# A change to a kernel

A Trainium2 kernel in raw Bass. Each change is traced through the code before it is run; then its result is given, and at the end why.

## The inputs

From the reference program:

~~~python
kernel_name = 'mk_early_fusion_d2_tok_img768_r4_c6d47e'
~~~

The reference program's inputs, by name, type and shape:

~~~text
x: float32 [32, 3, 96, 96]
txt: float32 [32, 32, 192]
L0_tok_ln_gamma: float32 [3840]
L0_tok_ln_beta: float32 [3840]
L0_tok_w: float32 [3840, 192]
L0_tok_b: float32 [192]
L0_attn_sp_w: float32 [16, 192]
L0_attn_sp_b: float32 [16]
L0_attn_in_w: float32 [576, 192]
L0_attn_in_b: float32 [576]
L0_attn_out_w: float32 [192, 192]
L0_attn_out_b: float32 [192]
L0_attn_qw: float32 []
L0_ffn_gate_weight: float32 [16, 192]
L0_ffn_Wg: float32 [16, 768, 192]
L0_ffn_Wu: float32 [16, 768, 192]
L0_ffn_Wd: float32 [16, 192, 768]
L0_ffn_Ws_g: float32 [384, 192]
L0_ffn_Ws_u: float32 [384, 192]
L0_ffn_Ws_d: float32 [192, 384]
L1_attn_W: float32 [4, 192, 192]
L1_attn_b: float32 [4, 192]
L1_attn_bn_gamma: float32 [4, 192]
L1_attn_bn_beta: float32 [4, 192]
L1_attn_bn_mean: float32 [4, 192]
L1_attn_bn_var: float32 [4, 192]
L1_ffn_P: float32 [8, 192, 16]
L1_ffn_C: float32 [8, 64, 16]
L1_ffn_W1: float32 [8, 64, 16, 32]
L1_ffn_b1: float32 [8, 64, 32]
L1_ffn_W2: float32 [8, 64, 32, 16]
L1_ffn_b2: float32 [8, 64, 16]
L1_ffn_G1: float32 [128, 64]
L1_ffn_g1b: float32 [64]
L1_ffn_G2: float32 [64, 192]
L1_ffn_g2b: float32 [192]
~~~

## The kernel

This version passes the check below. Parts that the changes do not touch are left out, as marked.

~~~python
from contextlib import ExitStack
import numpy as np
import concourse.bass as bass
from concourse import mybir
F32 = mybir.dt.float32
BF16 = mybir.dt.bfloat16
I32 = mybir.dt.int32
ALU = mybir.AluOpType
ACT = mybir.ActivationFunctionType
AX = mybir.AxisListType.X
ds = bass.ds
B, NI, NT, D = 32, 36, 32, 192
S = NI + NT
T = B * S
KD, DK = 2, 96
SL, NSL = 272, T // 272
BPS = SL // S
H, DH = 12, 16
HC = 3
PIX, PC, NPC = 960, 120, 8
PD = 3840
NPT, PSL, NPSL = B * NI, 288, 4
E, CAP, F, FS = 16, 272, 768, 384
SW = 91
ST = [SW, SW, CAP - 2 * SW]
FC, FSC = F // 128, FS // 128
SS, R, M, HH, G = 8, 16, 64, 32, 64
# ... lines 28 to 30 left out
BIG = 3.0e38
LN_EPS = 1e-5
def batches(ap):
    return ap.rearrange("p (b s) -> p b s", s=S)
def load_ahead(eng, dram, ahead, s_ahead):
    for name in ahead:
        eng.dma_start(ahead[name][:], dram[name]).then_inc(s_ahead, 16)
    eng.wait_ge(s_ahead, 16 * len(ahead))
def tokens_stage(nc, sb, ps, sem, dram, ahead, hT):
    with ExitStack() as st:
        x = sb(st, "x", [PC, NPC, NPT])
        w = sb(st, "w", [PC, NPC, 5, D])
        gam = sb(st, "gam", [PC, NPC, 5])
# ... lines 44 to 57 stand in the diff
        p_out = ps(st, "p_out", [DK, KD, 512])
# ... lines 59 to 65 stand in the diff
        def _(sp):
            sp.dma_start(gam[:], dram["gam"]).then_inc(s_small, 16)
            sp.dma_start(bet[:], dram["bet"]).then_inc(s_small, 16)
            sp.dma_start(tb[:], dram["tok_b"]).then_inc(s_small, 16)
            sp.dma_start(cnt[:], dram["cnt"]).then_inc(s_small, 16)
            sp.dma_start(w[:, 0:4], dram["tok_w"][:, 0:4]).then_inc(s_w, 16)
            sp.dma_start(x[:, 0:4], dram["pix"][:, 0:4]).then_inc(s_x, 16)
            sp.dma_start(hT[:], dram["h0"]).then_inc(s_h, 16)
            load_ahead(sp, dram, ahead, s_ahead)
# ... lines 75 to 103 stand in the diff
                    dve.wait_ge(s_gw, NPC * k)
                for c in range(NPC):
                    if k == 0:
                        dve.tensor_scalar(gw[:, c, :], w[:, c, k, :], gam[:, c, k:k + 1], None,
                                          ALU.mult).then_inc(s_gw, 1)
# ... lines 109 to 162 stand in the diff
        row_w = sb(st, name + "row_w", [DK, 2 * NSL - 1])
        spread = const["spread"]
        eps = sb(st, name + "eps", [NSL, 1])
        sq = sb(st, name + "sq", [DK, 2, KD, SL])
        sd = sb(st, name + "sd", [NSL, SL])
        rstd = sb(st, name + "rstd", [NSL, SL])
        p_mean = [ps(st, name + f"p_mean{j}", [DK, SL]) for j in range(2)]
        p_var = ps(st, name + "p_var", [NSL, SL])
        p_rstd = [ps(st, name + f"p_rstd{j}", [DK, SL]) for j in range(2)]
        s_c, s_mean, s_cen, s_sq, s_var = (sem(name + x) for x in ("c", "mean", "cen", "sq", "var"))
        s_sd, s_rstd, s_spr, s_xn = (sem(name + x) for x in ("sd", "rstd", "spr", "xn"))
# ... lines 174 to 180 left out
        def _(pool):
            pool.memset(mean_w[:], 1.0 / D).then_inc(s_c, 1)
            pool.memset(eps[:], LN_EPS).then_inc(s_c, 1)
            pool.memset(row_w[:], 0.0).then_inc(s_c, 1)
            pool.wait_ge(s_c, 3)
            pool.memset(row_w[:, NSL - 1:NSL], 1.0 / D).then_inc(s_c, 1)
        @block.scalar
        def _(act):
            for j in range(NSL):
                act.wait_ge(s_cen, j + 1)
                if j >= 2:
                    act.wait_ge(s_var, j - 1)
                act.activation(sq[:, j % 2], xn[:, :, cols[j]], ACT.Square).then_inc(s_sq, 1)
            act.wait_ge(s_c, 4)
            act.wait_ge(s_var, NSL)
            act.activation(sd[:], p_var[:], ACT.Sqrt, bias=eps[:]).then_inc(s_sd, 1)
        @block.vector
        def _(dve):
            for j in range(NSL):
                dve.wait_ge(s_mean, j + 1)
                dve.tensor_tensor(xn[:, :, cols[j]], hT[:, :, cols[j]],
                                  p_mean[j % 2][:].unsqueeze(1).broadcast_to([DK, KD, SL]),
                                  ALU.subtract).then_inc(s_cen, 1)
            dve.wait_ge(s_sd, 1)
            dve.reciprocal(rstd[:], sd[:]).then_inc(s_rstd, 1)
            for j in range(NSL):
                dve.wait_ge(s_spr, j + 1)
                dve.tensor_tensor(xn[:, :, cols[j]], xn[:, :, cols[j]],
                                  p_rstd[j % 2][:].unsqueeze(1).broadcast_to([DK, KD, SL]),
                                  ALU.mult).then_inc(s_xn, 1)
        @block.tensor
        def _(pe):
            def variance(j):
                pe.wait_ge(s_sq, j + 1)
                for k in range(KD):
                    mm = pe.matmul(p_var[:], row_w[:, NSL - 1 - j:2 * NSL - 1 - j], sq[:, j % 2, k],
                                   start=(j == 0 and k == 0), stop=(j == NSL - 1 and k == KD - 1))
                mm.then_inc(s_var, 1)
            pe.wait_ge(s_c, 4)
            for j in range(NSL):
                if j >= 2:
                    pe.wait_ge(s_cen, j - 1)
                for k in range(KD):
                    mm = pe.matmul(p_mean[j % 2][:], mean_w[:], hT[:, k, cols[j]],
                                   start=(k == 0), stop=(k == KD - 1))
                mm.then_inc(s_mean, 1)
                if j >= 1:
                    variance(j - 1)
            variance(NSL - 1)
            pe.wait_ge(s_rstd, 1)
            for j in range(NSL):
                if j >= 2:
                    pe.wait_ge(s_xn, j - 1)
                pe.matmul(p_rstd[j % 2][:], spread[:, j, :], rstd[:],
                          start=True, stop=True).then_inc(s_spr, 1)
def qstate_stage(nc, sb, ps, sem, dram, const, xn, state):
    N = 16
    with ExitStack() as st:
# ... lines 239 to 249 left out
        s_c, s_p, s_re, s_im, s_sq = (sem("qs_" + x) for x in ("c", "p", "re", "im", "sq"))
# ... lines 251 to 255 left out
        def _(pool):
            pool.memset(row_w[:], 0.0).then_inc(s_c, 1)
            pool.wait_ge(s_c, 1)
            pool.memset(row_w[:, NSL - 1:NSL], 1.0).then_inc(s_c, 1)
        @block.scalar
        def _(act):
            act.wait_ge(s_c, 2)
            for j in range(NSL):
                act.wait_ge(s_p, j + 1)
                act.activation(state[:, mine[j], 0], batches(p_a[j % 2][:]), ACT.Identity,
                               bias=bs[:, 0:1]).then_inc(s_re, 1)
                if j >= 2:
                    act.wait_ge(s_n, j - 1)
                act.activation(sq[:, j % 2], p_a[j % 2][:], ACT.Square,
                               bias=bs[:, 0:1]).then_inc(s_sq, 1)
            act.wait_ge(s_n, NSL)
            act.activation(nrm[:], p_n[:], ACT.Sqrt).then_inc(s_nrm, 1)
        @block.vector
        def _(dve):
            dve.wait_ge(s_c, 2)
            for j in range(NSL):
                dve.wait_ge(s_p, j + 1)
                dve.tensor_scalar(state[:, mine[j], 1], batches(p_b[j % 2][:]), bs[:, 1:2], bs[:, 2:3],
                                  ALU.add, ALU.mult).then_inc(s_im, 1)
            dve.wait_ge(s_nrm, 1)
            dve.tensor_scalar(inv[:], nrm[:], 1e-8, None, ALU.add).then_inc(s_inv, 1)
            dve.wait_ge(s_inv, 1)
            dve.reciprocal(inv[:], inv[:]).then_inc(s_inv, 1)
            dve.wait_ge(s_re, NSL)
            dve.wait_ge(s_im, NSL)
            for j in range(NSL):
                dve.wait_ge(s_spr, j + 1)
                for v in range(2):
                    dve.tensor_tensor(state[:, mine[j], v], state[:, mine[j], v], batches(p_s[j % 2][:]),
                                      ALU.mult).then_inc(s_q, 1)
        @block.tensor
        def _(pe):
            def squared_norm(j):
                pe.wait_ge(s_sq, j + 1)
                pe.matmul(p_n[:], row_w[:, NSL - 1 - j:2 * NSL - 1 - j], sq[:, j % 2],
                          start=(j == 0), stop=(j == NSL - 1)).then_inc(s_n, 1)
            pe.wait_ge(s_c, 2)
            for j in range(NSL):
                if j >= 2:
                    pe.wait_ge(s_sq, j - 1)
                    pe.wait_ge(s_im, j - 1)
                for p, v in ((p_a, 0), (p_b, 1)):
                    for k in range(KD):
                        mm = pe.matmul(p[j % 2][:], w[:, k, v, :], xn[:, k, cols[j]],
# ... lines 305 to 315 left out
def attention_stage(nc, sb, ps, sem, dram, const, hT, xn, state):
    GB = 2 * BPS
    NB = NSL // 2
    with ExitStack() as st:
# ... lines 320 to 329 left out
        xg = sb(st, "at_xg", [DK, 2, KD, SL])
        sg = sb(st, "at_sg", [16, 2, BPS, S])
# ... lines 332 to 334 left out
        xtok = [sb(st, f"at_xtok{j}", [S, D + 1]) for j in range(2)]
# ... lines 336 to 344 left out
        qout = [sb(st, f"at_qout{j}", [S, D]) for j in range(2)]
        ctxT = [sb(st, f"at_ctxT{j}", [128, HC, S]) for j in range(2)]
        p_s = ps(st, "at_p_s", [S, HC, 512])
        p_vx = ps(st, "at_p_vx", [S, 2, D])
# ... lines 349 to 356 left out
        p_q = p_co[0:S, HC * S:HC * S + D + 1]
        p_proj = [p_a[:, 0:SL], p_b[:, 0:SL]]
        p_out = p_a[0:DK, 0:KD * S].rearrange("p (k s) -> p k s", k=KD)
        n = lambda x: sem("at_" + x)
        s_c, s_gate = n("const"), n("gate")
        s_xg, s_sg = n("xg"), n("sg")
# ... lines 363 to 368 left out
        s_f, s_h = n("f"), n("h")
        block = st.enter_context(nc.Block())
        def late(i):
            return not isinstance(i, int) or i > 0
        def upcoming(b):
            x = [[0, 1], [2, 3], [4, 5], []][b % BPS]
# ... lines 375 to 380 stand in the diff
                pool.memset(xtok[j][:], 1.0).then_inc(s_c, 1)
                pool.memset(nmax[j][:], 0.0).then_inc(s_c, 1)
                pool.memset(kbd[j][:], 0.0).then_inc(s_c, 1)
                pool.memset(qbd[j][:], 0.0).then_inc(s_c, 1)
# ... lines 385 to 393 stand in the diff
                        pool.wait_ge(s_kbd, GB * i + b)
                        if b == 1:
                            pool.wait_ge(s_ov, GB * i + 1)
                            slice_copy(1, i)
                        else:
                            pool.wait_ge(s_ov, GB * i + BPS + 1)
                            slice_copy(0, i + 1)
                        pool.wait_ge(s_sg, 2 * i + 2 + b // BPS)
                    mine = slice((b % BPS) * S, (b % BPS + 1) * S)
                    if b % BPS == 0:
                        pool.wait_ge(s_qk, 12 * i + 6 * (b // BPS + 1))
                    if late(i) or b >= 2:
                        pool.wait_ge(s_s1, GB * i + b - 1)
                    pool.sem_inc(s_go, 1)
                    for r in range(4):
# ... lines 409 to 416 stand in the diff
        @block.scalar
        def _(act):
            def project(m, i, bank):
                g, v, c = m // 6 % 2, m // HC % 2, m % HC
                act.wait_ge(s_proj, 12 * i + m + 1)
                act.activation(qk[g][v][:, c, :], p_proj[bank], ACT.Identity, bias=b_qk[:, v, c:c + 1],
                               scale=0.25 if v == 0 else 1.0).then_inc(s_qk, 1)
            def step(b, i):
# ... lines 425 to 428 left out
                act.copy(xtok[j][:, 0:D], p_vx[:, 1, :]).then_inc(s_xtok, 1)
# ... lines 430 to 432 left out
                act.activation(fsq[:].rearrange("p v s -> p (v s)"), overlap, ACT.Square).then_inc(s_fsq, 1)
                act.wait_ge(s_s2, at)
                if late(i) or b >= 2:
                    act.wait_ge(s_pv, at - 2)
                act.activation(prob[j][:], scores, ACT.Exp).then_inc(s_prob, 1)
                ahead = upcoming(b)
                for m in ahead[:1]:
                    project(m, i, 1)
                act.wait_ge(s_fid, at)
# ... lines 442 to 448 stand in the diff
            act.mul(w_o[:], w_o[:], gate[:, 1:2]).then_inc(s_gate, 1)
            act.mul(b_o[:], b_o[:], gate[0:DK, 1:2]).then_inc(s_gate, 1)
            act.mul(b_qk[:, 0], b_qk[:, 0], 0.25).then_inc(s_gate, 1)
# ... lines 452 to 457 stand in the diff
                for b in range(GB):
                    step(b, i)
        @block.vector
        def _(dve):
            def maxima(b, i):
                dve.wait_ge(s_s1, GB * i + b + 1)
                dve.tensor_reduce(nmax[b % 2][:, :, :, DH], scores, AX, ALU.max, negate=True).then_inc(s_max, 1)
            def step(b, i):
# ... lines 466 to 470 left out
                for r in range(4):
                    rows = slice(32 * r, 32 * r + 32)
                    ins = dve.tensor_tensor(qbd[j][rows, :, r, :], maxT[rows], qk[g][0][rows, :, mine], ALU.add)
                ins.then_inc(s_qm, 1)
# ... lines 475 to 477 left out
                dve.tensor_tensor(vaug[j][:, :, 0:DH], p_vx[:, 0, :].rearrange("p (h d) -> p h d", h=H),
                                  b_v[:].rearrange("p (h d) -> p h d", h=H), ALU.add).then_inc(s_vaug, 1)
                dve.wait_ge(s_fsq, at)
                dve.tensor_tensor(fid[:], fsq[:, 0], fsq[:, 1], ALU.add).then_inc(s_fid, 1)
            def normalise(b, i):
                at, j = GB * i + b + 1, b % 2
                dve.wait_ge(s_pv, at)
                dve.reciprocal(rden[:], p_den[:]).then_inc(s_rden, 1)
                dve.wait_ge(s_q, at)
                dve.reciprocal(rq[:], p_q[:, D:D + 1]).then_inc(s_rq, 1)
# ... lines 488 to 490 left out
                dve.tensor_tensor(ctxT[j][:], p_ctx, rden[:], ALU.mult).then_inc(s_ctx, 1)
                dve.wait_ge(s_rq, at)
                dve.tensor_scalar(qout[j][:], p_q[:, 0:D], rq[:], None, ALU.mult).then_inc(s_qout, 1)
            def add(b, i):
                at = GB * i + b + 1
                dve.wait_ge(s_f, at)
                for k in range(KD):
                    hb = hT[:, k, ds(i * GB * S + b * S, S)]
# ... lines 499 to 505 stand in the diff
            dve.sem_inc(s_gate, 1)
            dve.wait_ge(s_gate, 7)
            dve.sem_inc(s_h, 1)
            def body(i):
                for b in range(GB):
                    maxima(b, i)
                    if late(i) or b >= 1:
                        dve.wait_ge(s_fexp, GB * i + b)
                    step(b, i)
                    if late(i) or b >= 2:
# ... lines 516 to 521 stand in the diff
            add(GB - 2, NB - 1)
            normalise(GB - 1, NB - 1)
            add(GB - 1, NB - 1)
        @block.tensor
        def _(pe):
            def project(m, i, bank):
                g, v, c = m // 6, m // HC % 2, m % HC
                for k in range(KD):
                    mm = pe.matmul(p_proj[bank], w_qk[:, k, v, c, :], xn[:, k, ds(i * 2 * SL + g * SL, SL)],
                                   start=(k == 0), stop=(k == KD - 1))
                mm.then_inc(s_proj, 1)
# ... lines 533 to 546 left out
            def local(b, i):
                at, g = GB * i + b + 1, b // BPS % 2
                mine = slice((b % BPS) * S, (b % BPS + 1) * S)
                if b % BPS == 0:
                    pe.wait_ge(s_xg, 2 * i + b // BPS + 1)
                    pe.wait_ge(s_sg, 2 * i + b // BPS + 1)
                if late(i) or b >= 1:
                    pe.wait_ge(s_vaug, at - 1)
                for k in range(KD):
                    mm = pe.matmul(p_vx[:, 0, :], xg[:, g, k, mine], w_v[:, k, :], start=(k == 0),
                                   stop=(k == KD - 1))
                for k in range(KD):
                    mm = pe.transpose(p_vx[:, 1, k * DK:(k + 1) * DK], xg[:, g, k, mine], ident[0:DK, 0:DK])
# ... lines 560 to 562 left out
                if late(i) or b >= 3:
                    pe.wait_ge(s_h, at - 2)
                pe.matmul(overlap, sg[:, g, b % BPS], state[:, ds(i * GB + b, 1)].rearrange("p b v s -> p (b v s)"),
# ... lines 566 to 597 left out
            def finish(b, i, last_overlap=None):
# ... lines 599 to 601 left out
                pe.wait_ge(s_fsq, last_overlap or at + 2)
                pe.wait_ge(s_h, at)
                for k in range(KD):
                    pe.matmul(p_out[:, k, :], qout[j][:, k * DK:(k + 1) * DK], ident_w[:],
                              start=True, stop=False)
                    for c in range(HC):
# ... lines 608 to 614 stand in the diff
                    first(b, i)
                    if late(i) or b >= 2:
                        finish(b - 2, i)
                    second(b, i)
                    if late(i) or b >= 1:
                        weigh(b - 1, i)
                    shifted_scores(b, i)
                    ahead = upcoming(b)
                    for m in ahead[:1]:
                        project(m, i, 1)
                    local(b + 1, i)
                    for m in ahead[1:]:
                        pe.wait_ge(s_qk, 12 * i + m)
                        project(m, i, 1)
            for m in range(6):
                if m >= 2:
                    pe.wait_ge(s_qk, m - 1)
                project(m, 0, m % 2)
# ... lines 633 to 638 stand in the diff
            finish(GB - 2, NB - 1, GB * NB)
            weigh(GB - 1, NB - 1)
            finish(GB - 1, NB - 1, GB * NB)
def route_stage(nc, sb, ps, sem, dram, const, xn, score, thr):
    with ExitStack() as st:
        w_r = const["w_r"]
# ... lines 645 to 656 left out
        sg = sb(st, "rt_sg", [128, FSC, SL])
        hid = sb(st, "rt_hid", [128, FSC, SL])
        yx = sb(st, "rt_yx", [S, 2, BPS, D])
        p_g = [ps(st, f"rt_p_g{j}", [128, SL]) for j in range(2)]
        p_u = [ps(st, f"rt_p_u{j}", [128, SL]) for j in range(2)]
        p_yx = [ps(st, f"rt_p_yx{j}", [S, 2, D]) for j in range(2)]
# ... lines 663 to 667 left out
        s_xs, s_gu, s_sg, s_hid, s_yxp, s_yx, s_st = (n("xs"), n("gu"), n("sg"), n("hid"), n("yxp"),
# ... lines 669 to 673 left out
        def _(sp):
            sp.sem_inc(s_st, 16)
            with sp.Fori(0, NSL) as i:
                sp.wait_ge(s_yx, BPS * (i + 1))
                sp.dma_start(y[:, ds(i, 1)].squeeze(1), yx[:, 0]).then_inc(s_st, 16)
                sp.dma_start(rows[:, ds(i, 1)].squeeze(1), yx[:, 1]).then_inc(s_st, 16)
            sp.wait_ge(s_st, 16 + 32 * NSL)
        @block.gpsimd
        def _(pool):
            pool.memset(thr[:], 0).then_inc(s_thr, 1)
            pool.sem_inc(s_yxp, BPS)
            with pool.Fori(0, NSL) as i:
                pool.wait_ge(s_yxp, BPS * (i + 1))
                pool.tensor_copy(xs[:], xn[:, :, ds(i * SL, SL)]).then_inc(s_xs, 1)
        @block.scalar
        def _(act):
            act.wait_ge(s_logit, 1)
            act.activation(score[:], p_r[:], ACT.Sigmoid).then_inc(s_score, 1)
            with act.Fori(0, NSL) as i:
                for c in range(FSC):
                    act.wait_ge(s_gu, FSC * i + c + 1)
                    act.wait_ge(s_hid, FSC * i + 1)
                    act.activation(sg[:, c, :], p_g[c % 2][:], ACT.Silu).then_inc(s_sg, 1)
# ... lines 697 to 701 left out
        def _(dve):
            dve.sem_inc(s_hid, 1)
            dve.wait_ge(s_score, 1)
            with dve.Fori(0, NSL) as i:
                for b in range(4):
                    at = 4 * i + b + 1
                    dve.wait_ge(s_thr, at)
                    dve.tensor_tensor(cand[:], thr[:], bit_i[:, ds(4 * i + b, 1)],
                                      ALU.bitwise_or).then_inc(s_cand, 1)
                    dve.wait_ge(s_cand, at)
                    dve.tensor_scalar(hit[:], score[:], cand[:].bitcast(F32), None, ALU.is_ge, ALU.add,
                                      accum_out=cnt[:]).then_inc(s_cnt, 1)
                    if b < FSC:
                        dve.wait_ge(s_sg, FSC * i + b + 1)
                        dve.tensor_tensor(hid[:, b, :], sg[:, b, :], p_u[b % 2][:],
                                          ALU.mult).then_inc(s_hid, 1)
                    dve.wait_ge(s_tot, at)
                    dve.tensor_scalar(keep[:], p_tot[:], CAP - 0.5, bit_f[:, ds(4 * i + b, 1)],
                                      ALU.is_ge, ALU.mult).then_inc(s_keep, 1)
# ... lines 721 to 723 left out
        def _(pe):
            for j in range(NSL):
                for k in range(KD):
                    mm = pe.matmul(p_r[:], w_r[:, k, 112 - 16 * j:240 - 16 * j],
                                   xn[:, k, j * SL:(j + 1) * SL], start=(j == 0 and k == 0),
# ... lines 729 to 733 left out
            with pe.Fori(0, NSL) as i:
                for c in range(FSC):
                    pe.wait_ge(s_hid, FSC * i + 1 + max(c - 1, 0))
                    for p, w in ((p_g, w_g), (p_u, w_u)):
                        for k in range(KD):
                            mm = pe.matmul(p[c % 2][:], w[:, k, c * 128:(c + 1) * 128],
                                           xn[:, k, ds(i * SL, SL)], start=(k == 0), stop=(k == KD - 1))
# ... lines 741 to 756 left out
def compact_stage(nc, sb, ps, sem, dram, const, score, thr, index, weight):
    NBT = T // S
    V = 5
    with ExitStack() as st:
# ... lines 761 to 779 left out
        part = [sb(st, f"cp_part{j}", [S, NBT, E], BF16) for j in range(3)]
# ... lines 781 to 792 left out
        s_c, s_d, s_cnt, s_p1, s_sel, s_p2, s_slot, s_pT = (n("const"), n("dve"), n("cnt"), n("p1"), n("sel"),
# ... lines 794 to 797 left out
        def _(pool):
            pool.memset(ones[:], 1.0).then_inc(s_c, 1)
            pool.memset(zero[:], 0.0).then_inc(s_c, 1)
        @block.vector
        def _(dve):
            done = [0]
            def step(ins):
                done[0] += 1
                ins.then_inc(s_d, 1)
                dve.wait_ge(s_d, done[0])
            dve.wait_ge(s_c, 2)
            t32 = thr[:].bitcast(F32)
            dve.tensor_scalar(above[:], score[:], t32, None, ALU.is_gt, ALU.add,
                              accum_out=cnt[:, 0:1]).then_inc(s_cnt, 1)
            dve.tensor_scalar(equal[:], score[:], t32, None, ALU.is_equal, ALU.add,
                              accum_out=cnt[:, 1:2]).then_inc(s_cnt, 1)
            dve.wait_ge(s_cnt, 2)
            step(dve.tensor_tensor_scan(run[:], ones[:], equal[:], 0.0, ALU.mult, ALU.add))
            dve.wait_ge(s_p1, 1)
            step(dve.tensor_scalar(room[:], p_cnt[:, 0:1], -1.0, float(CAP), ALU.mult, ALU.add))
            step(dve.tensor_tensor(room[:], room[:], p_off[:], ALU.subtract))
            step(dve.scalar_tensor_tensor(equal[:], run[:], room[:], equal[:], ALU.is_le, ALU.mult))
            dve.tensor_tensor(sel[:], above[:], equal[:], ALU.add).then_inc(s_sel, 1)
            dve.wait_ge(s_sel, 1)
            dve.tensor_tensor_scan(run[:], ones[:], sel[:], 0.0, ALU.mult, ALU.add).then_inc(s_sel, 1)
            dve.wait_ge(s_p2, 1)
            dve.wait_ge(s_sel, 2)
            step(dve.tensor_scalar(run[:], run[:], p_off[:], None, ALU.add))
            step(dve.tensor_tensor(run[:], run[:], sel[:], ALU.mult))
            dve.tensor_scalar(sel[:], run[:], -1.0, None, ALU.add).then_inc(s_slot, 1)
# ... lines 828 to 850 left out
            dve.sem_inc(s_use, 2)
# ... lines 852 to 867 left out
        def _(pe):
            pe.wait_ge(s_c, 2)
# ... lines 870 to 892 left out
def experts_stage(nc, sb, ps, sem, dram, const, ahead, index, weight):
    with ExitStack() as st:
# ... lines 895 to 901 left out
        sg = sb(st, "ex_sg", [128, 2, CAP])
# ... lines 903 to 909 left out
        s_got, s_w, s_mine = [n("got0"), n("got1")], [n("w0"), n("w1")], n("mine")
        s_xp, s_x, s_gu, s_sg, s_hid = n("xp"), n("x"), n("gu"), n("sg"), n("hid")
# ... lines 912 to 915 left out
        def _(sp):
            sp.sem_inc(s_yp, 6)
            with sp.Fori(0, E // 2) as i:
                for u in range(2):
                    sp.wait_ge(s_yp, 6 * i + 3 * (u + 1))
                    sp.dma_start(w_gu[u][:], dram["we_gu"][ds(2 * i + u, 1)].squeeze(0)).then_inc(s_w[u], 16)
                    sp.dma_start(w_d[u][:], dram["we_d"][ds(2 * i + u, 1)].squeeze(0)).then_inc(s_w[u], 16)
            load_ahead(sp, dram, ahead, s_ahead)
        @block.gpsimd
        def _(pool):
            pool.sem_inc(s_yo, 2)
# ... lines 927 to 936 left out
            for e in range(E):
                pool.wait_ge(s_y, e + 1)
                if e >= 1:
                    pool.wait_ge(s_add, 48 * e)
                    pool.sem_inc(s_yo, 1)
                for r in range(3):
                    pool.indirect_dma_start(
                        out=dram["y"], in_=yo[e % 2][0:ST[r], r, :], in_offset=None,
                        out_offset=bass.IndirectOffsetOnAxis(ap=index[0:ST[r], e, r:r + 1], axis=0),
                        bounds_check=T - 1, compute_op=ALU.add).then_inc(s_add, 16)
            pool.wait_ge(s_add, 48 * E)
        @block.scalar
        def _(act):
            act.sem_inc(s_x, 2 * KD)
            with act.Fori(0, E // 2) as i:
                def load(u):
# ... lines 953 to 955 left out
                    act.copy(mine[u][:], rows[:, ds(e, 1)].squeeze(1)).then_inc(s_mine, 1)
                    act.copy(wts[u][:], weight[:, ds(e, 1)].squeeze(1)).then_inc(s_mine, 1)
                def turn(u):
                    e = 2 * i + u
                    for k in range(KD):
                        act.wait_ge(s_xp, 3 * KD * e + 3 * (k + 1) + 1)
                        act.copy(xT[u][:, k, :], p_x[k][:]).then_inc(s_x, 1)
                load(0)
                for u in range(2):
                    e = 2 * i + u
                    turn(u)
                    for f in range(FC):
# ... lines 968 to 971 left out
                        act.activation(sg[:, f % 2, :], p_g[f % 2][:], ACT.Silu).then_inc(s_sg, 1)
        @block.vector
        def _(dve):
            dve.memset(rows[:, :, 2, :], 0.0).then_inc(s_blank, 1)
            dve.sem_inc(s_hid, 2)
            dve.sem_inc(s_free, 2)
            with dve.Fori(0, E // 2) as i:
                for u in range(2):
                    e = 2 * i + u
                    for f in range(FC):
                        dve.wait_ge(s_sg, FC * e + f + 1)
                        dve.tensor_tensor(hid[u][:, f, :], sg[:, f % 2, :], p_u[f % 2][:],
                                          ALU.mult).then_inc(s_hid, 1)
                    dve.wait_ge(s_yo, e + 1)
                    for r in range(3):
                        dve.wait_ge(s_yp, 3 * e + r + 7)
                        dve.tensor_scalar(yo[u][0:ST[r], r, :], p_y[r % 2][0:ST[r], :],
                                          wts[u][0:ST[r], r:r + 1], None, ALU.mult).then_inc(s_free, 1)
                    dve.wait_ge(s_free, 3 * e + 5)
                    dve.sem_inc(s_y, 1)
        @block.tensor
        def _(pe):
            pe.sem_inc(s_xp, 1)
            with pe.Fori(0, E // 2) as i:
                for u in range(2):
                    e = 2 * i + u
                    pe.wait_ge(s_mine, 4 * i + 2 * (u + 1))
                    for k in range(KD):
                        pe.wait_ge(s_x, KD * e + k + 3)
# ... lines 1001 to 1004 left out
                    pe.wait_ge(s_w[u], 32 * (i + 1))
                    pe.wait_ge(s_x, KD * e + 6)
# ... lines 1007 to 1020 left out
def merge_stage(nc, sb, ps, sem, dram, const, hT):
    NBT = T // S
    with ExitStack() as st:
# ... lines 1024 to 1027 left out
        s_in, s_now, s_p, s_h = (sem("mg_" + x) for x in ("in", "now", "p", "h"))
# ... lines 1029 to 1033 left out
        def _(act):
            act.wait_ge(s_in, 16)
            with act.Fori(0, NBT // 2) as i:
                for j in range(2):
                    act.wait_ge(s_p, 2 * i + j + 1)
                    act.copy(now[j][:], rows[:, ds(2 * i + j, 1)].squeeze(1)).then_inc(s_now, 1)
        @block.vector
        def _(dve):
            dve.sem_inc(s_h, 2)
            with dve.Fori(0, NBT // 2) as i:
                for j in range(2):
                    dve.wait_ge(s_p, 2 * i + j + 3)
                    hb = hT[:, :, ds(i * 2 * S + j * S, S)]
                    dve.tensor_tensor(hb, p_t[j][:], hb, ALU.add).then_inc(s_h, 1)
        @block.tensor
        def _(pe):
            pe.wait_ge(s_in, 16)
            pe.sem_inc(s_p, 2)
            with pe.Fori(0, NBT // 2) as i:
                for j in range(2):
                    pe.wait_ge(s_now, 2 * i + j + 1)
                    pe.wait_ge(s_h, 2 * i + j + 1)
# ... lines 1056 to 1058 left out
def spikes_stage(nc, sb, ps, sem, dram, const, hT, xn):
    with ExitStack() as st:
# ... lines 1061 to 1065 left out
        eps = sb(st, "sk_eps", [DK, 1])
        block_diag = const["block_diag"]
        xg = [sb(st, f"sk_xg{g}", [DK, KD, SL]) for g in range(2)]
# ... lines 1069 to 1079 left out
        s_c, s_sd, s_par, s_xg, s_qp, s_q, s_kvp, s_kv = (n("const"), n("sd"), n("par"), n("xg"), n("qp"),
                                                          n("q"), n("kvp"), n("kv"))
        s_ktp, s_kt, s_xap, s_xa, s_op, s_o, s_h = (n("ktp"), n("kt"), n("xap"), n("xa"), n("op"), n("o"),
                                                    n("h"))
        block = st.enter_context(nc.Block())
        GB = 2 * BPS
# ... lines 1086 to 1088 left out
        def _(pool):
            pool.memset(eps[:], 1e-5).then_inc(s_c, 1)
            with pool.Fori(0, NB) as i:
                for g in range(2):
                    hb = hT[:, :, ds(i * 2 * SL + g * SL, SL)]
                    pool.wait_ge(s_o, 2 * KD * i + KD * (g + 1))
                    pool.tensor_tensor(hb, hb, out[g][:], ALU.add).then_inc(s_h, 1)
# ... lines 1096 to 1230 left out
def lookup_stage(nc, sb, ps, sem, dram, const, xn, zmov, w1mov):
    QT = T // 4
    with ExitStack() as st:
# ... lines 1234 to 1263 left out
        s_zt, s_sp, s_sc, s_best, s_dif, s_ex, s_w = (n("zt"), n("sp"), n("sc"), n("best"), n("dif"),
# ... lines 1265 to 1268 left out
        s_out = [n(f"out{j}") for j in range(4)]
# ... lines 1270 to 1365 left out
        def _(dve):
# ... lines 1367 to 1382 left out
            def work(tiles, before):
                for j, at in tiles:
                    dve.wait_ge(s_sc, at)
                    dve.memset(gate[:, 2 * j:2 * j + 1], 0.0)
                    for s in range(SS):
                        ins = dve.max(best[j][:, s, :], sc[j][:, s, :])
# ... lines 1389 to 1393 left out
                for j, at in tiles:
                    dve.wait_ge(s_blank, at)
                    dve.memset(gate[:, 2 * j + 1:2 * j + 2], 0.0)
                    for s in range(SS):
                        ins = dve.match_replace(marked[j][:, s, :], best[j][:, s, :], sc[j][:, s, :], -BIG)
# ... lines 1399 to 1445 left out
def mixture_stage(nc, sb, ps, sem, dram, const, hT, zmov, w1mov, out):
    NC = SS * 16
    CG = 4
    with ExitStack() as st:
# ... lines 1450 to 1470 left out
        s_c, s_b, s_wt = n("const"), n("b"), [n(f"wt{s}") for s in range(SS)]
        s_ph, s_g, s_pw, s_hw, s_quad = n("ph"), n("g"), n("pw"), n("hw"), n("quad")
        s_comb, s_pg, s_gg, s_p2, s_res, s_out = (n("comb"), n("pg"), n("gg"), n("p2"), n("res"),
# ... lines 1474 to 1597 left out
def fusion_program(nc, dram, out):
    with ExitStack() as ctx:
        def sb(st, name, shape, dt=F32):
            return st.enter_context(nc.sbuf_tensor(name, shape, dt))
        def ps(st, name, shape, dt=F32):
            return st.enter_context(nc.psum_tensor(name, shape, dt))
        ids = []
        def sem(name):
            s = halves.enter_context(nc.semaphore(name))
            ids.append(s.num)
            return s
        hT = sb(ctx, "hT", [DK, KD, T])
        dram["rows"] = nc.dram_tensor("rows", (T, D), F32, kind="Internal").ap()
        dram["y"] = nc.dram_tensor("y", (T, D), F32, kind="Internal").ap()
        dram["wt"] = nc.dram_tensor("wt", (96, 2 * SS, T), BF16, kind="Internal").ap()
# ... lines 1613 to 1621 left out
        with ExitStack() as layer_0:
# ... lines 1623 to 1626 left out
            with ExitStack() as st:
                xn = sb(st, "xn1", [DK, KD, T + SL])
                state = sb(st, "state", [16, B + BPS, 2, S])
# ... lines 1630 to 1634 left out
            with ExitStack() as st:
                xn = sb(st, "xn2", [DK, KD, T])
# ... lines 1637 to 1641 left out
        with ExitStack() as st:
# ... lines 1643 to 1646 left out
            xn = sb(st, "xn3", [DK, KD, T])
            layernorm_stage(nc, sb, ps, sem, dram, const, hT, xn, "ln3_", spent)
            spikes_stage(nc, sb, ps, sem, dram, const, hT, xn)
        with ExitStack() as st:
            zmov, w1mov = sb(st, "zmov", [KZ, SS, T], BF16), sb(st, "w1mov", [KZ, SS, M * HH], BF16)
            with ExitStack() as look:
                xn = sb(look, "xn4", [DK, KD, T])
# ... lines 1654 to 1781 left out
~~~

## The check

Each version is built for the chip and then run in the instruction-level simulator with its race detector on. The run must end, and the outputs must be finite and agree with the reference within bounds. A version can fail by a data race, a semaphore race, a deadlock, NaN or inf, wrong values, a read of memory that it has not written, or a refusal by the build. The simulator fills memory that was never written with NaN and refuses most reads of bytes that still belong to an earlier tile. The race detector takes semaphore waits and drains, with what follows from them, as order. Queue order serves between TensorE's matmuls and transposes, except in the row-tile case below; on another engine it does not order a compute instruction's write after an earlier compute instruction's read, whatever the distance. It also counts as data races, when nothing orders them, two engines on one PSUM bank and 32-partition quadrant, reads included; two matmuls from different row tiles of one tiling mode into one bank and quadrant; and two Pool instructions in which different Q7 cores both read or both write the same 16 partitions, the cores being counted from each operand's start partition. A wait on an engine's compute instruction covers its earlier compute instructions. Most reads of SBUF or PSUM bytes last written under another tensor's name are refused, padding included.

## Change 1, to the kernel above

~~~diff
--- before.py
+++ after.py
@@ -44,14 +44,16 @@
         bet = sb(st, "bet", [PC, NPC, 5])
         cnt = sb(st, "cnt", [PC, NPC, PC])
         gw = sb(st, "gw", [PC, NPC, D])
-        xc = sb(st, "xc", [PC, NPC, PSL])
+        bw = sb(st, "bw", [PC, NPC, D])
+        bpart = sb(st, "bpart", [PC, NPC, D])
+        one = sb(st, "one", [PC, 1])
+        xc = [sb(st, f"xc{j}", [PC, NPC, PSL]) for j in range(2)]
         xsq = sb(st, "xsq", [PC, NPC, PSL])
         tb = sb(st, "tb", [DK, KD])
         bias = sb(st, "bias", [DK, KD])
         eps = sb(st, "eps", [DK, 1])
         sd = sb(st, "sd", [DK, PSL])
         rstd = sb(st, "rstd", [DK, PSL])
-        tmp = sb(st, "tmp", [DK, KD, PSL])
         p_bias = ps(st, "p_bias", [DK, KD])
         p_mean = ps(st, "p_mean", [PC, PSL])
         p_var = ps(st, "p_var", [DK, PSL])
@@ -59,7 +61,7 @@
         s_small, s_w, s_x, s_h = sem("t_small"), sem("t_w"), sem("t_x"), sem("t_h")
         s_gw, s_biasp, s_bias = sem("t_gw"), sem("t_biasp"), sem("t_bias")
         s_mean, s_xc, s_sq, s_var, s_sd = sem("t_mean"), sem("t_xc"), sem("t_sq"), sem("t_var"), sem("t_sd")
-        s_rstd, s_out, s_tmp, s_done = sem("t_rstd"), sem("t_out"), sem("t_tmp"), sem("t_done")
+        s_rstd, s_out, s_done, s_bw = sem("t_rstd"), sem("t_out"), sem("t_done"), sem("t_bw")
         s_ahead = sem("t_ahead")
         block = st.enter_context(nc.Block())
         @block.sync
@@ -75,29 +77,43 @@
         @block.gpsimd
         def _(pool):
             pool.memset(eps[:], LN_EPS).then_inc(s_small, 1)
+            pool.memset(one[:], 1.0).then_inc(s_small, 1)
+            pool.wait_ge(s_small, 66)
+            pool.wait_ge(s_w, 32)
+            for k in range(5):
+                part = bw if k == 0 else bpart
+                if k > 1:
+                    pool.wait_ge(s_bw, 2 * k - 1)
+                for c in range(NPC):
+                    ins = pool.tensor_scalar(part[:, c, :], w[:, c, k, :], bet[:, c, k:k + 1], None, ALU.mult)
+                ins.then_inc(s_bw, 1)
+                if k:
+                    pool.wait_ge(s_bw, 2 * k)
+                    pool.tensor_tensor(bw[:], bw[:], bpart[:], ALU.add).then_inc(s_bw, 1)
         @block.scalar
         def _(act):
             act.dma_start(w[:, 4:8], dram["tok_w"][:, 4:8]).then_inc(s_w, 16)
             act.dma_start(x[:, 4:8], dram["pix"][:, 4:8]).then_inc(s_x, 16)
-            act.wait_ge(s_small, 65)
+            act.wait_ge(s_small, 66)
+            act.sem_inc(s_sq, 1)
+            act.sem_inc(s_rstd, 1)
+            def variance(i, u):
+                act.wait_ge(s_xc, i + 1)
+                act.activation(xsq[:], xc[u][:], ACT.Square).then_inc(s_sq, 1)
+                act.wait_ge(s_var, i + 1)
+                act.wait_ge(s_rstd, i + 1)
+                act.activation(sd[:], p_var[:], ACT.Sqrt, bias=eps[:]).then_inc(s_sd, 1)
+            with act.Fori(0, NPSL // 2) as i:
+                for u in range(2):
+                    variance(2 * i + u, u)
             act.wait_ge(s_bias, 1)
-            act.wait_ge(s_h, 16)
-            act.sem_inc(s_sq, 1)
-            act.sem_inc(s_done, 1)
-            with act.Fori(0, NPSL) as i:
-                act.wait_ge(s_xc, i + 1)
-                act.activation(xsq[:], xc[:], ACT.Square).then_inc(s_sq, 1)
-                act.wait_ge(s_var, i + 1)
-                act.activation(sd[:], p_var[:], ACT.Sqrt, bias=eps[:]).then_inc(s_sd, 1)
-                act.wait_ge(s_tmp, i + 1)
-                for k in range(KD):
-                    act.activation(
-                        batches(hT[:, k, :])[:, ds(i * 8, 8), 0:NI],
-                        tmp[:, k, :].rearrange("p (b s) -> p b s", s=NI),
-                        ACT.Identity, bias=bias[:, k:k + 1]).then_inc(s_done, 1)
+            act.wait_ge(s_done, NPSL + 1)
+            for k in range(KD):
+                act.activation(batches(hT[:, k, :])[:, :, 0:NI], batches(hT[:, k, :])[:, :, 0:NI],
+                               ACT.Identity, bias=bias[:, k:k + 1])
         @block.vector
         def _(dve):
-            dve.wait_ge(s_small, 65)
+            dve.wait_ge(s_small, 66)
             dve.wait_ge(s_w, 32)
             for k in range(5):
                 if k:
@@ -109,54 +125,80 @@
                     else:
                         dve.scalar_tensor_tensor(gw[:, c, :], w[:, c, k, :], gam[:, c, k:k + 1],
                                                  gw[:, c, :], ALU.mult, ALU.add).then_inc(s_gw, 1)
+            dve.wait_ge(s_x, 32)
+            dve.wait_ge(s_h, 16)
+            dve.sem_inc(s_done, 1)
+            dve.sem_inc(s_out, 1)
+            def centre(i, u):
+                dve.wait_ge(s_mean, i + 1)
+                dve.tensor_tensor(xc[u][:], x[:, :, ds(i * PSL, PSL)],
+                                  p_mean[:].unsqueeze(1).broadcast_to([PC, NPC, PSL]),
+                                  ALU.subtract).then_inc(s_xc, 1)
+            def scale(i):
+                dve.wait_ge(s_done, i + 1)
+                dve.wait_ge(s_sd, i + 1)
+                dve.reciprocal(rstd[:], sd[:]).then_inc(s_rstd, 1)
+                dve.wait_ge(s_rstd, i + 2)
+                dve.wait_ge(s_out, i + 2)
+                for k in range(KD):
+                    ins = dve.tensor_tensor(batches(hT[:, k, :])[:, ds(i * 8, 8), 0:NI],
+                                            p_out[:, k, 0:PSL].rearrange("p (b s) -> p b s", s=NI),
+                                            rstd[:].rearrange("p (b s) -> p b s", s=NI), ALU.mult)
+                ins.then_inc(s_done, 1)
+            centre(0, 0)
+            centre(1, 1)
+            scale(0)
+            with dve.Fori(1, NPSL // 2) as i:
+                centre(2 * i, 0)
+                scale(2 * i - 1)
+                centre(2 * i + 1, 1)
+                scale(2 * i)
+            scale(NPSL - 1)
             dve.wait_ge(s_biasp, 1)
             dve.tensor_tensor(bias[:], p_bias[:], tb[:], ALU.add).then_inc(s_bias, 1)
-            dve.wait_ge(s_x, 32)
-            with dve.Fori(0, NPSL) as i:
-                dve.wait_ge(s_mean, i + 1)
-                dve.wait_ge(s_out, i + 1)
-                dve.wait_ge(s_sq, i + 1)
-                dve.tensor_tensor(xc[:], x[:, :, ds(i * PSL, PSL)],
-                                  p_mean[:].unsqueeze(1).broadcast_to([PC, NPC, PSL]),
-                                  ALU.subtract).then_inc(s_xc, 1)
-                dve.wait_ge(s_sd, i + 1)
-                dve.reciprocal(rstd[:], sd[:]).then_inc(s_rstd, 1)
-                dve.wait_ge(s_rstd, i + 1)
-                dve.wait_ge(s_out, i + 2)
-                dve.wait_ge(s_done, 2 * i + 1)
-                dve.tensor_tensor(tmp[:], p_out[:, :, 0:PSL],
-                                  rstd[:].unsqueeze(1).broadcast_to([DK, KD, PSL]),
-                                  ALU.mult).then_inc(s_tmp, 1)
         @block.tensor
         def _(pe):
-            pe.wait_ge(s_small, 65)
-            pe.wait_ge(s_w, 32)
-            for k in range(KD):
-                for c in range(NPC):
-                    for j in range(5):
-                        mm = pe.matmul(p_bias[:, k:k + 1], w[:, c, j, k * DK:(k + 1) * DK],
-                                       bet[:, c, j:j + 1], start=(c == 0 and j == 0),
-                                       stop=(c == NPC - 1 and j == 4))
-            mm.then_inc(s_biasp, 1)
-            pe.sem_inc(s_out, 1)
-            pe.wait_ge(s_gw, 5 * NPC)
+            pe.wait_ge(s_small, 66)
             pe.wait_ge(s_x, 32)
-            with pe.Fori(0, NPSL) as i:
+            def mean(i):
                 for c in range(NPC):
                     mm = pe.matmul(p_mean[:], cnt[:, c, :], x[:, c, ds(i * PSL, PSL)],
                                    start=(c == 0), stop=(c == NPC - 1))
                 mm.then_inc(s_mean, 1)
-                pe.wait_ge(s_xc, i + 1)
+            def project(i, u):
+                pe.wait_ge(s_done, i + 1)
                 for k in range(KD):
                     for c in range(NPC):
                         mm = pe.matmul(p_out[:, k, 0:PSL], gw[:, c, k * DK:(k + 1) * DK],
-                                       xc[:, c, :], start=(c == 0), stop=(c == NPC - 1))
+                                       xc[u][:, c, :], start=(c == 0), stop=(c == NPC - 1))
                 mm.then_inc(s_out, 1)
+            def variance(i):
                 pe.wait_ge(s_sq, i + 2)
                 for c in range(NPC):
                     mm = pe.matmul(p_var[:], cnt[:, c, 0:DK], xsq[:, c, :],
                                    start=(c == 0), stop=(c == NPC - 1))
                 mm.then_inc(s_var, 1)
+            mean(0)
+            pe.wait_ge(s_gw, 5 * NPC)
+            pe.wait_ge(s_xc, 1)
+            mean(1)
+            variance(0)
+            project(0, 0)
+            with pe.Fori(1, NPSL // 2) as i:
+                for u in range(2):
+                    pe.wait_ge(s_xc, 2 * i + u)
+                    mean(2 * i + u)
+                    variance(2 * i + u - 1)
+                    project(2 * i + u - 1, 1 - u)
+            pe.wait_ge(s_xc, NPSL)
+            variance(NPSL - 1)
+            project(NPSL - 1, 1)
+            pe.wait_ge(s_bw, 9)
+            for k in range(KD):
+                for c in range(NPC):
+                    mm = pe.matmul(p_bias[:, k:k + 1], bw[:, c, k * DK:(k + 1) * DK], one[:],
+                                   start=(c == 0), stop=(c == NPC - 1))
+            mm.then_inc(s_biasp, 1)
 def layernorm_stage(nc, sb, ps, sem, dram, const, hT, xn, name, spent=None):
     with ExitStack() as st:
         mean_w = sb(st, name + "mean_w", [DK, DK])
@@ -375,6 +417,10 @@
             return [6 * (b // BPS + 1) + m for m in x]
         @block.gpsimd
         def _(pool):
+            def slice_copy(g, i):
+                pool.tensor_copy(xg[:, g], xn[:, :, ds(i * 2 * SL + g * SL, SL)]).then_inc(s_xg, 1)
+                pool.tensor_copy(sg[:, g], state[:, ds(i * GB + g * BPS, BPS), 0, :]).then_inc(s_sg, 1)
+            slice_copy(0, 0)
             pool.memset(ones[:], 1.0).then_inc(s_c, 1)
             for j in range(2):
                 pool.memset(vaug[j][:], 0.0).then_inc(s_c, 1)
@@ -385,9 +431,7 @@
             pool.memset(xn[:, :, T:T + SL], 0.0).then_inc(s_c, 1)
             pool.memset(state[:, B:B + BPS], 0.0).then_inc(s_c, 1)
             pool.wait_ge(s_c, 13)
-            def slice_copy(g, i):
-                pool.tensor_copy(xg[:, g], xn[:, :, ds(i * 2 * SL + g * SL, SL)]).then_inc(s_xg, 1)
-                pool.tensor_copy(sg[:, g], state[:, ds(i * GB + g * BPS, BPS), 0, :]).then_inc(s_sg, 1)
+            pool.wait_ge(s_sg, 1)
             def body(i):
                 for b in range(GB):
                     if b in (1, BPS + 1):
@@ -409,8 +453,6 @@
                         rows = slice(32 * r, 32 * r + 32)
                         ins = pool.tensor_copy(kbd[b % 2][rows, :, r, :], qk[b // BPS][1][rows, :, mine])
                     ins.then_inc(s_kbd, 1)
-            slice_copy(0, 0)
-            pool.wait_ge(s_sg, 1)
             body(0)
             with pool.Fori(1, NB) as i:
                 body(i)
@@ -442,7 +484,6 @@
                 act.activation(fexp[j][:], fid[:], ACT.Exp).then_inc(s_fexp, 1)
                 for m in ahead[1:]:
                     project(m, i, 1)
-            act.wait_ge(s_c, 13)
             act.activation(gate[:, 0:1], qw[:], ACT.Sigmoid).then_inc(s_gate, 1)
             act.wait_ge(s_gate, 3)
             act.mul(ident_w[:], ident[0:S, 0:S], gate[0:S, 0:1]).then_inc(s_gate, 1)
@@ -452,6 +493,7 @@
             act.wait_ge(s_gate, 7)
             for m in range(6):
                 project(m, 0, m % 2)
+            act.wait_ge(s_c, 13)
             for b in range(GB):
                 step(b, 0)
             with act.Fori(1, NB) as i:
@@ -499,7 +541,6 @@
                     ins = dve.scalar_tensor_tensor(hb, p_out[:, k, :], b_o[:, k:k + 1], hb,
                                                    ALU.add, ALU.add)
                 ins.then_inc(s_h, 1)
-            dve.wait_ge(s_c, 13)
             dve.wait_ge(s_gate, 1)
             dve.tensor_scalar(gate[:, 1:2], gate[:, 0:1], -1.0, 1.0, ALU.mult, ALU.add).then_inc(s_gate, 1)
             dve.wait_ge(s_gate, 2)
@@ -516,6 +557,7 @@
                         add(b - 2, i)
                     if late(i) or b >= 1:
                         normalise(b - 1, i)
+            dve.wait_ge(s_c, 13)
             body(0)
             with dve.Fori(1, NB) as i:
                 body(i)
@@ -608,7 +650,6 @@
                         mm = pe.matmul(p_out[:, k, :], w_o[:, c, k * DK:(k + 1) * DK], ctxT[j][:, c, :],
                                        start=False, stop=(c == HC - 1))
                 mm.then_inc(s_f, 1)
-            pe.wait_ge(s_c, 13)
             pe.sem_inc(s_ov, 1)
             def body(i):
                 for b in range(GB):
@@ -633,6 +674,7 @@
             pe.wait_ge(s_qk, 5)
             local(0, 0)
             pe.wait_ge(s_gate, 7)
+            pe.wait_ge(s_c, 13)
             body(0)
             with pe.Fori(1, NB) as i:
                 body(i)
~~~

### Trace

1. Hunks in order.
- Tensors: `bw`, `bpart`, `one` are new, `xc` becomes two tiles, and `tmp` goes.
- Semaphores: `s_tmp` out, `s_bw` in.
- Pool: new `one` memset and a `bw` accumulation over k = 0..4.
- ACT: threshold 66, `variance`, then a final in-place bias pass on `hT`.
- DVE: `centre` and `scale` are software-pipelined, and `bias` moves last.
- PE: `mean`, `variance`, `project` are pipelined, and `p_bias` moves last, made from `bw` and `one`.
- Attention, Pool: `slice_copy(0, 0)` moves ahead of the memsets.
- Attention, ACT, DVE, PE: `wait_ge(s_c, 13)` moves later.

2. Constants: T = 2176, PSL = 288 = 8·36, NPSL = 4, NPC = 8, KD = 2. `s_small` gets four DMAs of 16 plus two memsets, which is 66. All four engines wait for 66, the whole total, so no partial mix can meet it.

3. Pool, `s_bw`. k=0 writes `bw`, giving 1. k=1 writes `bpart` (2), waits 2, adds (3). k=2 waits 3 before rewriting `bpart` (4), waits 4, adds (5). k=3 ends at 7, k=4 at 9. Each read-after-write and each rewrite of `bpart` has its wait; the increment on the last c covers the earlier seven. PE waits 9. All operands are SBUF, start at partition 0 and have 120 partitions, so each Q7 core stays on its own rows. Pool may not touch PSUM, and here it does not.

4. Does the bias keep its value? Before: sum over c, j of w·bet. Now `bw` = sum over j of w·bet, and the matmul with `one` sums partitions and c. The same quantity results. `one` is written before `s_small` 66. The group k=1 starts after k=0 is complete in the bank, so clearing the bits loses no partial sum.

5. PE against DVE on `p_mean`. `mean(0)`; wait `s_xc` 1; `mean(1)`; in the loop (i=1 only) wait 2, `mean(2)`, wait 3, `mean(3)`. `centre(i)` waits `s_mean` i+1 and gives `s_xc` i+1. Each rewrite follows the read of the previous mean, so the bank has one user at a time.

6. Is `xc[u]` overwritten too early? `centre(2, 0)` follows `scale(0)`, which waited `s_out` 2 and `s_sd` 1. `s_out` holds the DVE seed 1 plus `project(0)`; `s_sd` 1 is Sqrt(0), later on ACT than Square(0). Both readers of `xc[0]` are done. `centre(3, 1)` follows `scale(1)`, with `s_out` 3 and `s_sd` 2: both readers of `xc[1]` are done. The projects use xc[0], xc[1] (1-u with u=0), xc[0], xc[1]: parity right.

7. `xsq` and `p_var`. Square(i+1) on ACT follows `wait_ge(s_var, i + 1)`, so PE has read `xsq`. `variance(i+1)` on PE waits `s_sq` i+3: the seed plus Square(i+1), which comes after Sqrt(i) on ACT. So Sqrt(i)'s read of `p_var` is over before PE writes the bank again.

8. `sd` and `rstd`. Sqrt(i) waits `s_rstd` i+1: seed plus i reciprocals, so reciprocal(i-1) has read `sd`. Could a DVE increment stand in for the ACT seed? Reciprocal(0) needs `s_sd` 1, after the seed in ACT's stream, so it cannot. On DVE, queue order would not protect the rewrite of `rstd`, but `dve.wait_ge(s_done, i + 1)` stands before the reciprocal, and `s_done` i+1 is the seed plus i finished scales. Its read waits `s_rstd` i+2. Closed in both directions.

9. `p_out`. `project(i)` waits `s_done` i+1, `scale(i)` waits `s_out` i+2. For i=0: seed 1, then `s_out` becomes 2 after the project. For i=3: project waits 4 (seed and scales 0..2), scale waits 5 (seed and four projects). No later project can supply a missing count, as it would need the scale first.

10. Deadlock walk. DVE: gw to 40, seeds, centre 0 and 1, scale 0. PE: mean 0, `s_gw` 40, `s_xc` 1, mean 1, variance 0, project 0. ACT: Square 0, Sqrt 0. Scale 0 is free to run. Loop trip i=1: PE wait 2, mean 2; DVE centre 2; PE variance 1, project 1 (`s_done` 2); DVE scale 1; PE wait 3, mean 3; DVE centre 3; variance 2, project 2; scale 2. Tail: `s_xc` 4, variance 3, project 3, scale 3, then `p_bias`, `bias`, ACT. ACT waits `s_bias` only after its four variances, so no cycle forms.

11. `hT`. The DMA of h0 is ordered by DVE's `wait_ge(s_h, 16)` before the scales. Slice indices i·8, with (2i-1)·8 = 8 and 2i·8 = 16 at i=1, then 24: all 32 batches are covered. ACT waits `s_done` 5 and `s_bias` 1, then adds the bias over [96, 32, 36] in place. Output and input patterns are identical, and each k is touched once. Text columns 36:68 stay untouched.

12. PSUM sharing. `p_bias` is now written while ACT or DVE may still be at work on slice 3. `p_var` (1152 bytes) cannot share a 2 KiB bank with both `p_bias` and `p_mean`, and `p_out` fills two whole banks. `p_mean`'s last reader, centre 3, is behind `s_xc` 4. The old code already let Sqrt(i) run beside mean(i+1), so those two are in different banks.

13. Space: +12288 (`bw`, `bpart`) +9216 (`xc`) -2304 (`tmp`) +4 bytes. The printed token tiles with `hT` come to about 137.5 KB of roughly 208 KiB; the size of `ahead` is left out, so the total cannot be formed.

14. Attention, Pool. `slice_copy(0, 0)` reads xn columns 0:272 and state batches 0:4, finished by earlier stages. The memsets touch xn columns 2176:2448 and state 32:36: disjoint per k. `s_sg` 1 is still waited before `body(0)`.

15. What runs before `s_c` 13 now? The printed memsets are `ones`, `vaug`, `xtok`, `nmax`, `kbd`, `qbd`, and the xn and state padding. ACT: gate, muls, `project` into `qk`. DVE: gate arithmetic and seeds. PE: six projections of xn columns 0:272, and `local(0, 0)` on `xg`, `w_v`, `ident`, `sg`, state batch 0, behind `s_xg` 1 and `s_sg` 1. None of these is a memset target. PE's xn reads beside the Pool padding memset are interleaved over k but share no byte; layernorm's DVE write and ACT read of neighbouring columns have the same form. Lines 560-562 of `local` are not shown.

16. Do first uses still wait? ACT's `copy(xtok...)` lies in `step`, after its `s_c` 13. DVE's `nmax`, `qbd`, `vaug` writes lie in `body(0)`, after its wait. PE waits before `body(0)`; Pool waits before copying into `kbd`. `s_ov`'s seed stays first in PE's stream. `s_gate` still runs 1, 2, 3, then four muls to 7, and needs nothing from `s_c`.

17. Weighing: no fault was found. The riskiest new access is DVE's rewrite of `xc[0]` in `centre(2 * i, 0)`, closed by `dve.wait_ge(s_out, i + 2)` and `dve.wait_ge(s_sd, i + 1)` in the preceding scale. What is left is the unseen space total and the Pool `tensor_scalar` with a pointer scalar, on which the Trainium skill states no bar. The forecast is a pass.

Verdict before the run: it passes the check (chance of passing: 88 in 100).

### Result

The version passed the check.

## Why change 1 passed

A near version was refused by the build:

~~~text
ValueError: I-97: Engine Pool is invalid for TensorScalarPtr instruction. Must be DVE. A scalar_tensor_tensor runs only on the Vector engine (DVE), and the compiler refuses the program. Use nc.vector.scalar_tensor_tensor
  line 1816, in kernel: fusion_program(nc, dram, out)
  line 1664, in fusion_program: tokens_stage(nc, sb, ps, sem, dram, const, hT)
  line 76, in tokens_stage: @block.gpsimd
  line 90, in _: pool.scalar_tensor_tensor(bw[:, c, :], w[:, c, k, :], bet[:, c, k:k + 1],
~~~

From that version to this one (the hunks that bear on the fault; 2 others are left out):

~~~diff
--- before.py
+++ after.py
@@ -46,4 +46,5 @@
         gw = sb(st, "gw", [PC, NPC, D])
         bw = sb(st, "bw", [PC, NPC, D])
+        bpart = sb(st, "bpart", [PC, NPC, D])
         one = sb(st, "one", [PC, 1])
         xc = [sb(st, f"xc{j}", [PC, NPC, PSL]) for j in range(2)]
@@ -81,13 +82,13 @@
             pool.wait_ge(s_w, 32)
             for k in range(5):
+                part = bw if k == 0 else bpart
+                if k > 1:
+                    pool.wait_ge(s_bw, 2 * k - 1)
+                for c in range(NPC):
+                    ins = pool.tensor_scalar(part[:, c, :], w[:, c, k, :], bet[:, c, k:k + 1], None, ALU.mult)
+                ins.then_inc(s_bw, 1)
                 if k:
-                    pool.wait_ge(s_bw, NPC * k)
-                for c in range(NPC):
-                    if k == 0:
-                        pool.tensor_scalar(bw[:, c, :], w[:, c, k, :], bet[:, c, k:k + 1], None,
-                                           ALU.mult).then_inc(s_bw, 1)
-                    else:
-                        pool.scalar_tensor_tensor(bw[:, c, :], w[:, c, k, :], bet[:, c, k:k + 1],
-                                                  bw[:, c, :], ALU.mult, ALU.add).then_inc(s_bw, 1)
+                    pool.wait_ge(s_bw, 2 * k)
+                    pool.tensor_tensor(bw[:], bw[:], bpart[:], ALU.add).then_inc(s_bw, 1)
         @block.scalar
         def _(act):
@@ -190,5 +194,5 @@
             variance(NPSL - 1)
             project(NPSL - 1, 1)
-            pe.wait_ge(s_bw, 5 * NPC)
+            pe.wait_ge(s_bw, 9)
             for k in range(KD):
                 for c in range(NPC):
~~~

The rule that decides the case comes from the near version's message. `scalar_tensor_tensor` runs only on the Vector engine, so the build refuses it when Pool issues it. The fused multiply-add into `bw` had to be split to stay on Pool.

In this version `pool.tensor_scalar(part[:, c, :], ...)` forms the product, and `pool.tensor_tensor(bw[:], bw[:], bpart[:], ALU.add)` adds it. The build accepted both.

The split adds a buffer that is rewritten, and so needs new order. `pool.wait_ge(s_bw, 2 * k)` puts the add after the products. `pool.wait_ge(s_bw, 2 * k - 1)` keeps the next products from overwriting `bpart` while the add reads it, and orders successive updates of `bw`.

The count is one increment for k = 0 and two for each of k = 1 to 4, which makes 9. `pe.wait_ge(s_bw, 9)` therefore stands behind the last add. The old total was 5 · 8 = 40; left at `5 * NPC`, that wait could never be met (not run).

The near version was stopped at the build, so its run shows nothing about races or values.

On a chip. No chip run of this version is shown, and a pass in the simulator leaves that open.

The trace in hindsight. The forecast was right. Step 3 decided most of it: it recounts `s_bw` as 1, 3, 5, 7, 9 and closes each reuse of `bpart`. Step 12 is incomplete: it never rules out `p_bias` (8 bytes) and `p_var` (1152 bytes) in one bank, though PE may write `p_bias` while ACT still reads `p_var` for slice 3. Step 17 left Pool's `tensor_scalar` with a pointer scalar as a guess, and the build accepted it. Step 13 could not form the space total because `ahead` is unseen; the pass shows that it fits. Step 15 rests partly on left-out lines of `local`.

To carry over. When arithmetic moves to Pool, check each instruction's legality there, `scalar_tensor_tensor` above all. If one is split in two, recount the semaphore total and check both the wait before the temporary is read and the one before it is rewritten.
